# Graph aggregation loop: placement of the parameter-column and centred router-weight preparation among the hot-matrix trips

A Trainium2 kernel in Tile, reviewed for correctness before it was run.

## The reference

~~~python
import numpy as np
import jax
import jax.numpy as jnp
def _softmax(x, axis=-1):
    return jax.nn.softmax(x, axis=axis)
def _gelu(x):
    return jax.nn.gelu(x, approximate=True)
def _silu(x):
    return jax.nn.silu(x)
def _sigmoid(x):
    return jax.nn.sigmoid(x)
def _layernorm(x, axis=-1, eps=1e-05):
    m = jnp.mean(x, axis=axis, keepdims=True)
    v = jnp.var(x, axis=axis, keepdims=True)
    return (x - m) / jnp.sqrt(v + eps)
def _scatter_add(tgt, idx, src, axis=0):
    return tgt.at[idx].add(src)
def _segment_sum(src, seg, n):
    return jax.ops.segment_sum(src, seg, n)
kernel_name = 'mk_gnn_ffn_d1_gnn_r8_b6500b'
def setup_inputs(seed: int=0):
    np.random.seed(seed)
    _w = jnp.asarray
    def _rec_inputs():
        import jax
        import jax.numpy as jnp
        _gk = jax.random.key(seed)
        x = -0.0002928 + 1 * jax.random.normal(jax.random.fold_in(_gk, 1), (2048, 256), jnp.float32)
        _s = jax.random.randint(jax.random.fold_in(_gk, 2), (32768,), 0, 2048, jnp.int32)
        _d = jax.random.randint(jax.random.fold_in(_gk, 3), (32768,), 0, 2048, jnp.int32)
        _loop = jnp.arange(2048, dtype=jnp.int32)
        src = jnp.concatenate([_s, _d, _loop])
        dst = jnp.concatenate([_d, _s, _loop])
        _o = jnp.argsort(dst, stable=True)
        src = src[_o]
        dst = dst[_o]
        edge_weight = 0.000469736 + 0.999927 * jax.random.normal(jax.random.fold_in(_gk, 12), (67584,), jnp.float32)
        node_vec1 = jax.random.uniform(jax.random.fold_in(_gk, 13), (2048, 1), jnp.float32, 0.0, 1)
        return (x, src, dst, edge_weight, node_vec1)
    x, src, dst, edge_weight, node_vec1 = _rec_inputs()
    def _L0_gnn_setup():
        import jax, jax.numpy as jnp
        import numpy as np
        IN_FEATURES = 2048
        OUT_FEATURES = 2048
        NNZ = 125000
        BATCH = 256
        key = jax.random.key(seed)
        k1, k2, k3 = jax.random.split(key, 3)
        x = jax.random.normal(k1, (IN_FEATURES, BATCH), dtype=jnp.float32)
        values = jax.random.normal(k2, (NNZ,), dtype=jnp.float32)
        indices = jax.random.randint(k3, (2, NNZ), 0, OUT_FEATURES, dtype=jnp.int64)
        bias = jnp.zeros((OUT_FEATURES, 1), dtype=jnp.float32)
        return {'x': x, 'values': values, 'indices': indices, 'bias': bias}
    _L0_gnn_all = _L0_gnn_setup()
    _L0_gnn_in = {k: v for k, v in _L0_gnn_all.items() if k in ()}
    del _L0_gnn_all
    def _L0_ffn_setup():
        import jax, jax.numpy as jnp
        import numpy as np
        TOP_K = 2
        LN_EPS = 1e-05
        key = jax.random.key(seed)
        ks = jax.random.split(key, 8)
        B, S, D, E, H = (16, 1024, 256, 8, 1024)
        x = jax.random.normal(ks[0], (B, S, D), dtype=jnp.float32)
        Wr = jax.random.normal(ks[1], (D, E), dtype=jnp.float32) * 0.1
        br = jnp.zeros((E,), dtype=jnp.float32)
        ln_g = jnp.ones((E, D), dtype=jnp.float32)
        ln_b = jnp.zeros((E, D), dtype=jnp.float32)
        W1 = jax.random.normal(ks[2], (E, D, H), dtype=jnp.float32) * (1.0 / np.sqrt(D))
        b1 = jnp.zeros((E, H), dtype=jnp.float32)
        W2 = jax.random.normal(ks[3], (E, H, D), dtype=jnp.float32) * (1.0 / np.sqrt(H))
        b2 = jnp.zeros((E, D), dtype=jnp.float32)
        return {'x': x, 'Wr': Wr, 'br': br, 'ln_g': ln_g, 'ln_b': ln_b, 'W1': W1, 'b1': b1, 'W2': W2, 'b2': b2}
    _L0_ffn_all = _L0_ffn_setup()
    _L0_ffn_in = {k: v for k, v in _L0_ffn_all.items() if k in ('Wr', 'br', 'ln_g', 'ln_b', 'W1', 'b1', 'W2', 'b2')}
    del _L0_ffn_all
    return {'x': x, 'src': src, 'dst': dst, 'edge_weight': edge_weight, 'node_vec1': node_vec1, 'L0_ffn_Wr': _L0_ffn_in['Wr'], 'L0_ffn_br': _L0_ffn_in['br'], 'L0_ffn_ln_g': _L0_ffn_in['ln_g'], 'L0_ffn_ln_b': _L0_ffn_in['ln_b'], 'L0_ffn_W1': _L0_ffn_in['W1'], 'L0_ffn_b1': _L0_ffn_in['b1'], 'L0_ffn_W2': _L0_ffn_in['W2'], 'L0_ffn_b2': _L0_ffn_in['b2']}
def reference(x, src, dst, edge_weight, node_vec1, L0_ffn_Wr, L0_ffn_br, L0_ffn_ln_g, L0_ffn_ln_b, L0_ffn_W1, L0_ffn_b1, L0_ffn_W2, L0_ffn_b2):
    import jax
    import jax.numpy as jnp
    def _L0_gnn_ref(x, values, indices, bias):
        import jax, jax.numpy as jnp
        import numpy as np
        IN_FEATURES = 2048
        OUT_FEATURES = 2048
        NNZ = 125000
        BATCH = 256
        row = indices[0]
        col = indices[1]
        gathered = values[:, None] * x[col]
        out = jax.ops.segment_sum(gathered, row, num_segments=OUT_FEATURES)
        return out + bias
    def _L0_ffn_ref(x, Wr, br, ln_g, ln_b, W1, b1, W2, b2):
        import jax, jax.numpy as jnp
        import numpy as np
        TOP_K = 2
        LN_EPS = 1e-05
        B, S, D = x.shape
        N = B * S
        xt = x.reshape(N, D)
        logits = xt @ Wr + br
        probs = jax.nn.softmax(logits, axis=-1)
        top_p, top_idx = jax.lax.top_k(probs, TOP_K)
        weights = top_p / top_p.sum(axis=-1, keepdims=True)
        mu = xt.mean(axis=-1, keepdims=True)
        var = ((xt - mu) ** 2).mean(axis=-1, keepdims=True)
        xn = (xt - mu) * jax.lax.rsqrt(var + LN_EPS)
        xe = xn[None, :, :] * ln_g[:, None, :] + ln_b[:, None, :]
        h = jax.nn.gelu(jnp.einsum('end,edh->enh', xe, W1) + b1[:, None, :], approximate=False)
        y = jnp.einsum('enh,ehd->end', h, W2) + b2[:, None, :]
        y_tok = jnp.transpose(y, (1, 0, 2))
        sel = jnp.take_along_axis(y_tok, top_idx[:, :, None], axis=1)
        out = (weights[:, :, None] * sel).sum(axis=1)
        return out.reshape(B, S, D)
    edge_index = jnp.stack([src, dst])
    x = x + _L0_gnn_ref(_layernorm(x, axis=-1), edge_weight, edge_index, node_vec1)
    x = x + _L0_ffn_ref(_layernorm(x, axis=-1)[None], L0_ffn_Wr, L0_ffn_br, L0_ffn_ln_g, L0_ffn_ln_b, L0_ffn_W1, L0_ffn_b1, L0_ffn_W2, L0_ffn_b2)[0]
    return x
~~~

## The kernel before

This version deadlocked:

~~~text
DeadlockException: Deadlock detected!
Tile pk_547 (needed by I-549, InstMatmult from kernel.py::411) is waiting for a slot of tag 'pk' (without tag= or offset=, a tile's tag is its name) of pool 'ps_k' (bufs=1); all of that tag's slots are held by pk_528.
If the tiles on a line above must be live at the same time, raise bufs= for their tag or give some of them another tag.
  line 1013, in kernel: with tile.TileContext(nc) as tc:
~~~

Parts that the change does not touch are left out, as marked.

~~~python
from contextlib import ExitStack
from functools import partial
import concourse.bass as bass
import concourse.tile as tile
from concourse import mybir
from concourse._compat import with_exitstack
from concourse.bass import ds
from concourse.masks import make_identity
F32 = mybir.dt.float32
BF16 = mybir.dt.bfloat16
F16 = mybir.dt.float16
I32 = mybir.dt.int32
AF = mybir.ActivationFunctionType
OP = mybir.AluOpType
AX = mybir.AxisListType
PSUM = bass.MemoryType.PSUM
DRAM = bass.MemoryType.DRAM
WAITS = mybir.DependencyInfo(mybir.DependencyClass.Sync, mybir.DependencyReason.DATA)
P = 128
EPS = 1e-5
@with_exitstack
def kernel_body(
# ... lines 23 to 38 left out
):
    nc = tc.nc
    N, D = x.shape
    NE, _, H = W1.shape
    E = src.shape[0]
    NB = N // P
    EJ = E // P
    KD = D // P
    KH = H // P
    GC = 2
    NG = N // GC
    GQ = NG // P
    RK = NB * GC
    GB = P // GC
    GH = GB // 2
    QP = P // RK
    CB = 4
    STEP = E // NG
    BACK = 4 * STEP
    RUN_0 = 2 * BACK + P
    TS = 256
    TT = TS // P
    SURE = (2 * N // P - NE) // TT
    NF = (2 * N // P + NE - 1) // TT
    NU = NF + NE
    DX = D + NE
    RW = D + 4
    AHEAD = 2
    EARLY = 3
    consts = ctx.enter_context(tc.tile_pool(name="consts", bufs=1))
    small = ctx.enter_context(tc.tile_pool(name="small", bufs=2))
    dram = ctx.enter_context(tc.tile_pool(name="dram", bufs=1, space=DRAM))
    gnn = ctx.enter_context(ExitStack())
    xpool = gnn.enter_context(tc.tile_pool(name="xpool", bufs=1))
    acc = consts.tile([P, NB, DX], F32, name="acc")
    xv = x.rearrange("(b p) d -> p b d", p=P)
    xn_sb = xpool.tile([P, NB, DX], F32, name="xn_sb")
    cols_1 = gnn.enter_context(tc.tile_pool(name="cols_1", bufs=CB))
    ps_s = gnn.enter_context(tc.tile_pool(name="ps_s", bufs=2, space=PSUM))
    edges = gnn.enter_context(ExitStack())
    cols_0 = edges.enter_context(tc.tile_pool(name="cols_0", bufs=CB))
    pool = lambda name, bufs, **k: edges.enter_context(tc.tile_pool(name=name, bufs=bufs, **k))
    find = pool("find", 1)
    eps_sb = consts.tile([P, 1], F32, name="eps_sb")
    nc.vector.memset(eps_sb, EPS)
    warm_s = small.tile([P, 1], F32, name="warm_s", bufs=1)
    nc.scalar.activation(warm_s, eps_sb, AF.Sqrt)
    run_0 = find.tile([P, RUN_0], I32, name="run_0")
# ... lines 87 to 91 left out
    first_i = find.tile([P, 1], I32, name="first_i")
    nc.sync.dma_start(first_i, dst.rearrange("(p j) -> p j", p=P)[:, 0:1])
    wr_sb = consts.tile([P, KD, NE], F32, name="wr_sb")
    nv_rows = small.tile([NB, P], F32, name="nv_rows", bufs=1)
    b1_rows = small.tile([NE * KH, P], F32, name="b1_rows", bufs=1)
    g_rows = small.tile([NE * KD, P], F32, name="g_rows", bufs=1)
    be_rows = small.tile([NE * KD, P], F32, name="be_rows", bufs=1)
    br_sb = consts.tile([P, NE], F32, name="br_sb")
# ... lines 100 to 112 left out
    col0 = consts.tile([P, GQ], F32, name="col0")
    nc.gpsimd.iota(col0, pattern=[[GC * P, GQ]], base=0, channel_multiplier=GC,
                   allow_small_or_imprecise_dtypes=True)
    mid = find.tile([P, GQ], F32, name="mid")
    nc.gpsimd.iota(mid[:, 0:1], pattern=[[0, 1]], base=-BACK, channel_multiplier=STEP,
                   allow_small_or_imprecise_dtypes=True)
    iota_p = consts.tile([P, P], F32, name="iota_p")
    nc.gpsimd.iota(iota_p, pattern=[[1, P]], base=0, channel_multiplier=0,
                   allow_small_or_imprecise_dtypes=True)
    ident = consts.tile([P, P], F32, name="ident")
    make_identity(nc, ident)
    colp = consts.tile([P, GQ], F32, name="colp")
    nc.vector.tensor_scalar(colp, col0, 1.0, -0.5, op0=OP.mult, op1=OP.add)
    nc.vector.tensor_scalar(mid[:, 0:1], mid[:, 0:1], 0.0, RUN_0 / 2, op0=OP.max, op1=OP.add)
    col16 = consts.tile([P, GQ], F32, name="col16")
    nc.vector.tensor_scalar(col16, col0, -float(NB), None, op0=OP.mult)
    colm = consts.tile([P, GQ], F32, name="colm")
    nc.vector.tensor_scalar(colm, col0, -1.0, -0.5, op0=OP.mult, op1=OP.add)
    c15 = consts.tile([P, 1], F32, name="c15")
    nc.vector.memset(c15, 1.5)
    ones = consts.tile([P, P], F32, name="ones")
    nc.vector.memset(ones, 1.0)
    iota_b = consts.tile([P, P], BF16, name="iota_b")
    nc.vector.tensor_copy(iota_b, iota_p)
    jp = consts.tile([P, P], I32, name="jp")
    nc.gpsimd.iota(jp, pattern=[[1, P]], base=0, channel_multiplier=-1)
    before = consts.tile([P, P], BF16, name="before")
    nc.vector.tensor_scalar(before, jp, 0.0, None, op0=OP.is_gt)
    ones_b = consts.tile([P, P], BF16, name="ones_b")
    nc.vector.memset(ones_b, 1.0)
    eps2_sb = consts.tile([P, 1], F32, name="eps2_sb")
    nc.vector.memset(eps2_sb, EPS * EPS)
    tok1 = consts.tile([P, NB, 4], F16, name="tok1")
    nc.gpsimd.iota(tok1, pattern=[[P, NB], [0, 4]], base=1, channel_multiplier=1,
                   allow_small_or_imprecise_dtypes=True)
    spare_r = consts.tile([P, TT], F32, name="spare_r")
    nc.gpsimd.iota(spare_r, pattern=[[P, TT]], base=N, channel_multiplier=1,
                   allow_small_or_imprecise_dtypes=True)
    seen = consts.tile([P, NE], F32, name="seen")
    nc.gpsimd.iota(seen, pattern=[[NB, NE]], base=0, channel_multiplier=0,
                   allow_small_or_imprecise_dtypes=True)
    lists = consts.tile([P, P], F32, name="lists")
    slot_e = consts.tile([P, NU], F32, name="slot_e")
    tile_0 = consts.tile([P, TT, NU], F32, name="tile_0")
    slot_i = consts.tile([1, NU + 2], I32, name="slot_i")
    xr_d = dram.tile([N + TS, RW], F32, name="xr_d")
    y_d = dram.tile([N + TS, D], F32, name="y_d")
    cols_d = dram.tile([NE, P, KH + 2 * KD], F32, name="cols_d")
    none = consts.tile([P, RW], F32, name="none")
    nc.vector.memset(none, 0.0)
    nc.vector.memset(none[:, D:D + 2], -1.0)
    iota_h = consts.tile([P, P], F16, name="iota_h")
# ... lines 165 to 168 left out
    used_q = find.tile([P, GQ], F32, name="used_q")
    blk = find.tile([P, GQ], F32, name="blk")
    blk_i = find.tile([P, GQ], I32, name="blk_i")
    at = find.tile([P, GQ], F32, name="at")
    at_i = find.tile([P, GQ], I32, name="at_i")
    def find_blocks(pf, q0, q1):
        less = find.tile([P, GQ, P], F32, name="less")
# ... lines 176 to 183 left out
    def get_run(q):
        runs[q] = find.tile([P, EJ], I32, name="run", bufs=3)
# ... lines 186 to 191 left out
    def count_before(q):
        sign = find.tile([P, RUN_0], BF16, name="sign")
        nc.scalar.activation(sign[:, :runs[q].shape[1]], runs[q], AF.Sign, bias=colp[:, q:q + 1],
                             scale=-1.0, accum_out=at[:, q:q + 1])
    def get_win(q):
# ... lines 197 to 200 left out
        for name, t, dt in (("s", src, I32), ("d", dst, I32), ("w", edge_weight, F32)):
            w = find.tile([P, P], dt, name=f"win_{name}", bufs=3)
            nc.gpsimd.indirect_dma_start(
                out=w,
                out_offset=None,
                in_=one_d(t),
                in_offset=bass.IndirectOffsetOnAxis(ap=at_i[:, q:q + 1], axis=0),
            )
            wins[q].append(w)
    def block_stats(bn, mv, t, blocks):
        for b in blocks:
            nc.vector.bn_stats(bn[:, b, :], t[:, b, :D])
            nc.vector.bn_aggr(mv[:, b, :], bn[:, b, :])
    prep = pool("prep", 2)
    keys = pool("keys", 3)
    hotl = pool("hotl", 2)
    hotr = pool("hotr", 2)
    rowsp = pool("rowsp", 3)
    ps_k = pool("ps_k", 1, space=PSUM)
    ps_a = pool("ps_a", 3, space=PSUM)
    two = lambda t, g, n: t[:, g * GH:(g + 1) * GH, None, :].to_broadcast([P, GH, n // 2, 2])
    pair = lambda n: iota_b[:, None, :n].rearrange("p o (n t) -> p o n t", t=2) \
                                        .to_broadcast([P, GH, n // 2, 2])
    parts = {}
    def low_key(q):
        b_i = prep.tile([P, P], I32, name="b_i")
        nc.vector.tensor_scalar(b_i, wins[q][0], 7, None, op0=OP.arith_shift_right)
        f = prep.tile([P, 2, P], F32, name="f")
        nc.vector.scalar_tensor_tensor(f[:, 0, :], b_i, -float(P), wins[q][0], op0=OP.mult,
                                       op1=OP.add)
        return b_i, f
    def high_key(q, b_i, f):
        cl = prep.tile([P, P], F32, name="cl")
        nc.scalar.activation(cl, wins[q][1], AF.Identity, bias=col16[:, q:q + 1],
                             scale=float(NB))
        nc.vector.tensor_tensor(f[:, 1, :], cl, b_i, OP.add)
    def keys_of(q):
        b_i, f = low_key(q)
        high_key(q, b_i, f)
        return f
    def turn_key(q, f, i):
        if i == 0:
            parts[q] = (keys.tile([P, 2, P, 2], BF16, name="k2"), None,
                        ps_k.tile([P, 3, P], F32, name="pk"))
        k2, _, pk = parts[q]
        nc.tensor.transpose(pk[:, i, :], f[:, i, :], ident)
        nc.scalar.copy(k2[:, i], pk[:, i, :, None].to_broadcast([P, P, 2]))
    def turn_weights(q):
        k2, _, pk = parts[q]
        nc.tensor.transpose(pk[:, 2, :], wins[q][2], ident)
        w2 = keys.tile([P, P, 3, 2], BF16, name="w2")
        nc.scalar.copy(w2[:, :, 0, :], pk[:, 2, :, None].to_broadcast([P, P, 2]))
        parts[q] = (k2, w2, pk[:, 2, :])
    def count_own(q):
        own = prep.tile([P, P], F32, name="own")
        nc.scalar.activation(own, wins[q][1], AF.Abs, bias=colm[:, q:q + 1], scale=1.0)
        nc.scalar.activation(own, own, AF.Relu, bias=c15, scale=-1.0,
                             accum_out=used_q[:, q:q + 1])
    def turn_keys(q, f):
        turn_key(q, f, 0)
        turn_key(q, f, 1)
        turn_weights(q)
        count_own(q)
    def next_part(q, i):
        k2, w2, rest = parts[q]
        r = prep.tile([P, P], F32, name=f"r{i}")
        nc.vector.tensor_tensor(r, rest, w2[:, :, i - 1, 0], OP.subtract)
        nc.scalar.copy(w2[:, :, i, :], r[:, :, None].to_broadcast([P, P, 2]))
        parts[q] = (k2, w2, r)
    def make_hl(n):
        k2, g = parts[n // 4][0], n % 4
        hl = hotl.tile([P, GH, P], BF16, name="hl")
        nc.vector.tensor_tensor(hl.rearrange("p g (n t) -> p g n t", t=2),
                                two(k2[:, 0], g, P), pair(P), OP.is_equal)
        return hl
    def make_eq(n):
        k2, g = parts[n // 4][0], n % 4
        eq = hotr.tile([P, GH, RK], BF16, name="eq")
        nc.vector.tensor_tensor(eq.rearrange("p g (n t) -> p g n t", t=2),
                                two(k2[:, 1], g, RK), pair(RK), OP.is_equal)
        return eq
    def make_hr(n, eq):
        w2, g = parts[n // 4][1], n % 4
        hr = hotr.tile([P, GH, 3, RK], BF16, name="hr")
        w = w2[:, g * GH:(g + 1) * GH].rearrange("p g i t -> p (g i) t")
        nc.vector.tensor_tensor(
            hr.rearrange("p g i (n t) -> p (g i) n t", t=2),
            eq[:, :, None, :].to_broadcast([P, GH, 3, RK]),
            w[:, :, None, :].to_broadcast([P, GH * 3, RK // 2, 2]), OP.mult)
        return hr
    def make_hots(n):
        hl = make_hl(n)
        return hl, make_hr(n, make_eq(n))
    def make_cols(n, hl, hr):
        cb, h = n // 2, n % 2
        if h == 0:
            ads[cb] = dram.tile([P, NB, P], F32, name="ad", bufs=CB)
        ad_v = ads[cb].rearrange("(m j) b r -> (j b) m r", m=GB // QP)
        ar = rowsp.tile([P, GH // QP, P], F32, name="ar")
        for m0 in range(0, GH // QP, 4):
            pa = ps_a.tile([P, 4, P], F32, name="pa")
            for m in range(4):
                for i in range(3):
                    for j in range(QP):
                        g = (m0 + m) * QP + j
                        nc.tensor.matmul(pa[j * RK:(j + 1) * RK, m, :], hr[:, g, i, :],
                                         hl[:, g, :], start=(i == 0), stop=(i == 2),
                                         tile_position=(0, j * RK))
            nc.scalar.copy(ar[:, m0:m0 + 4, :], pa)
        nc.sync.dma_start(ad_v[:, h * GH // QP:(h + 1) * GH // QP, :], ar)
        if h == 1:
            acs[cb] = (cols_0, cols_1)[cb // CB % 2].tile([P, NB, P], F32, name="ac")
            nc.sync.dma_start(acs[cb], ads[cb])
    def dense(g, b):
        pa = ps_s.tile([P, 2, 512], F32, name="py1")
        for i in range(2):
            for c in range(CB):
                nc.tensor.matmul(pa[:, i, :DX], acs[g * CB + c][:, b + i, :],
                                 xn_sb[:, g * CB + c, :], start=(c == 0), stop=(c == CB - 1))
        return b, pa
    def add(b, pa):
        nc.vector.tensor_add(acc[:, b:b + 2, :], acc[:, b:b + 2, :], pa[:, :, :DX])
    ads, acs = {}, {}
    ET = mybir.EngineType
    ALL = {ET.DVE, ET.Pool, ET.PE, ET.Activation, ET.SP}
    with tc.manual_schedule(engines=ALL):
        bn = small.tile([P, NB, 6], F32, name="bn", bufs=1)
        mv = small.tile([P, NB, 2], F32, name="mv", bufs=1)
        count_before(0)
        get_win(0)
        first = find.tile([P, 1], F32, name="first")
        nc.vector.tensor_copy(first, first_i)
        diag = find.tile([P, P], F32, name="diag")
        nc.vector.tensor_scalar(diag, ident, first, None, op0=OP.mult)
        pf = ps_s.tile([P, 2, 512], F32, name="py1")[:, 0, :P]
        nc.tensor.matmul(pf, ones, diag, start=True, stop=True)
        find_blocks(pf, 1, GQ)
        get_run(1)
        get_run(2)
        get_run(3)
        b_i, f = low_key(0)
        turn_key(0, f, 0)
        block_stats(bn, mv, acc, range(0, 1))
        high_key(0, b_i, f)
        turn_key(0, f, 1)
        hl = make_hl(0)
        turn_weights(0)
        next_part(0, 1)
        eq = make_eq(0)
        next_part(0, 2)
        block_stats(bn, mv, acc, range(1, 2))
        hots = {0: (hl, make_hr(0, eq))}
        count_before(1)
        count_own(0)
        get_win(1)
        late = []
        NH = 2 * NB
        for n in range(NH):
            q = n // 4
            if n + 1 < NH:
                hots[n + 1] = make_hots(n + 1)
            f = None
            if n == 1:
                f = keys_of(1)
                fq = 1
            if n == 2:
                next_part(1, 1)
                next_part(1, 2)
            if n % 4 == 0 and q + 1 < GQ:
                if q + 2 < GQ:
                    count_before(q + 2)
                if q:
                    next_part(q + 1, 1)
            elif n % 4 == 1 and q + 1 < GQ:
                if q + 2 < GQ:
                    get_win(q + 2)
                    if q + 4 < GQ:
                        get_run(q + 4)
                if q:
                    next_part(q + 1, 2)
            elif n % 4 == 3 and q + 2 < GQ:
                f = keys_of(q + 2)
                fq = q + 2
            for p in late:
                add(*p)
            late = []
            make_cols(n, *hots.pop(n))
            g, k = divmod(n - 2 * CB - 1, 2 * CB)
            if g >= 0 and k < 2 * CB - 1:
                for b in range(2 * k, 2 * k + (4 if k == 2 * CB - 2 else 2), 2):
                    late.append(dense(g, b))
            if f is not None:
                turn_keys(fq, f)
            if n < 4:
                block_stats(bn, mv, acc, range(max(4 * n, 2), 4 * n + 4))
            if n == 3:
                sd = small.tile([P, NB], F32, name="sd", bufs=1)
                nc.scalar.activation(sd, mv[:, :, 1], AF.Sqrt, bias=eps_sb, scale=1.0)
                rs = small.tile([P, NB], F32, name="rs", bufs=1)
                nc.vector.reciprocal(rs, sd)
                shift = small.tile([P, NB], F32, name="shift", bufs=1)
                nc.vector.scalar_tensor_tensor(shift, mv[:, :, 0], -1.0, rs, op0=OP.mult,
                                               op1=OP.mult)
            if n == 1:
                tr = ps_k.tile([P, 3, P], F32, name="pk").rearrange("p a b -> p (a b)")
                nt = NE * KH + 2 * NE * KD + NB
                cols = consts.tile([P, nt], F32, name="cols")
                o = 0
                for rows in (b1_rows, g_rows, be_rows, nv_rows):
                    m = rows.shape[0]
                    nc.tensor.transpose(tr[:, o:o + m], rows, ident[:m, :m])
                    o += m
                for k in range(KD):
                    nc.tensor.matmul(tr[:, nt:nt + NE], ones, wr_sb[:, k, :], start=(k == 0),
                                     stop=(k == KD - 1))
                nc.scalar.copy(cols, tr[:, :nt])
                nv_c = cols[:, NE * (KH + 2 * KD):]
                by_e = consts.tile([P, NE, KH + 2 * KD], F32, name="by_e")
                o = 0
                for lo, m in ((0, KH), (KH, KD), (KH + KD, KD)):
                    nc.vector.tensor_copy(by_e[:, :, lo:lo + m],
                                          cols[:, o:o + NE * m].rearrange("p (e n) -> p e n", n=m))
                    o += NE * m
                nc.sync.dma_start(cols_d.rearrange("e p c -> p e c"), by_e)
                wc = consts.tile([P, KD, NE], F32, name="wc")
                nc.vector.scalar_tensor_tensor(
                    wc, tr[:, None, nt:nt + NE].to_broadcast([P, KD, NE]), -1.0 / D, wr_sb,
                    op0=OP.mult, op1=OP.add)
            if 4 <= n < 8:
                for b in range(4 * (n - 4), 4 * (n - 3)):
                    nc.scalar.activation(xn_sb[:, b, :D], acc[:, b, :D], AF.Identity,
                                         bias=shift[:, b:b + 1], scale=rs[:, b:b + 1])
            if 6 <= n < 10:
                b0 = 4 * (n - 6)
                pl = ps_s.tile([P, 2, 512], F32, name="py1")
                for b in range(4):
                    for k in range(KD):
                        nc.tensor.matmul(pl[:, 0, b * NE:(b + 1) * NE], xT[:, 2 * b + k, :],
                                         wc[:, k, :], start=(k == 0), stop=(k == KD - 1))
                nc.scalar.copy(xn_sb[:, b0:b0 + 4, D:],
                               pl[:, 0, :4 * NE].rearrange("p (b e) -> p b e", e=NE))
            if 5 <= n < 9:
                b0 = 4 * (n - 5)
                pt = ps_s.tile([P, 2, 512], F32, name="py1").rearrange("p a (b r) -> p (a b) r",
                                                                       r=P)
                for b in range(4):
                    for k in range(KD):
                        nc.tensor.transpose(pt[:, 2 * b + k, :],
                                            xn_sb[:, b0 + b, k * P:(k + 1) * P], ident)
                xT = rowsp.tile([P, GH // QP, P], F32, name="ar")
                nc.scalar.copy(xT, pt)
            if 6 <= n < 10:
                for b in range(4 * (n - 6), 4 * (n - 5)):
                    nc.scalar.activation(acc[:, b, :D], acc[:, b, :D], AF.Identity,
                                         bias=nv_c[:, b:b + 1], scale=1.0)
            if n == 10:
                less_m = small.tile([P, NB], F32, name="less_m", bufs=1)
                nc.vector.scalar_tensor_tensor(less_m, mv[:, :, 0], -1.0, nv_c, op0=OP.mult,
                                               op1=OP.subtract)
                nc.vector.tensor_tensor(acc[:, :, D:], xn_sb[:, :, D:],
                                        sd[:, :, None].to_broadcast([P, NB, NE]), OP.mult)
                nc.sync.dma_start(xr_d[N:, :].rearrange("(t p) c -> p t c", p=P),
                                  none[:, None, :].to_broadcast([P, TT, RW]))
                nc.sync.dma_start(y_d[N:, :].rearrange("(t p) d -> p t d", p=P),
                                  none[:, None, :D].to_broadcast([P, TT, D]))
            if n == NH - 3:
                used = small.tile([P, 1], F32, name="used", bufs=1)
                nc.vector.tensor_reduce(used, used_q, AX.X, OP.add)
                used_i = small.tile([1, 1], I32, name="used_i", bufs=1)
                pu = ps_k.tile([P, 3, P], F32, name="pk")[:, 0, :1]
                nc.tensor.matmul(pu, ones, used, start=True, stop=True)
                nc.vector.tensor_copy(used_i, pu[0:1, :])
        for p in late:
            add(*p)
        late = []
    edges.close()
    _, (n_used,) = nc.values_load_multi_w_load_instructions(
        used_i, min_val=0, max_val=E,
        skip_runtime_bounds_check_because="a count of edges",
    )
    xn_d = dram.tile([N, DX], F32, name="xn_d")
    last_g = NB // CB - 1
    with tc.If(n_used < E):
        nc.sync.dma_start(xn_d.rearrange("(b p) d -> p b d", p=P), xn_sb)
        nc.sync.dma_start(acc[:, :, :D], xv)
        for b in range(NB):
            nc.vector.tensor_scalar(acc[:, b, :D], acc[:, b, :D], nv_c[:, b:b + 1], None,
                                    op0=OP.add)
        nc.vector.tensor_tensor(acc[:, :, D:], xn_sb[:, :, D:],
                                sd[:, :, None].to_broadcast([P, NB, NE]), OP.mult)
        for c in range(CB):
            nc.vector.memset(acs[last_g * CB + c], 0.0)
        by_tile = lambda t: t.rearrange("(t p o) -> t p o", p=P, o=1)
        with tc.tile_pool(name="any", bufs=2) as anyp, tc.tile_pool(
            name="ps_any", bufs=2, space=PSUM
        ) as ps_any:
            off = anyp.tile([P, NB], F32, name="off", bufs=1)
            nc.gpsimd.iota(off, pattern=[[-P, NB]], base=0, channel_multiplier=0,
                           allow_small_or_imprecise_dtypes=True)
            with tc.For_i(0, E // P, 1) as t:
                cells = []
                for name, a, dt in (("s_t", src, I32), ("d_t", dst, I32),
                                    ("w_t", edge_weight, F32)):
                    cell = anyp.tile([P, 1], dt, name=name)
                    nc.sync.dma_start(cell, by_tile(a)[ds(t, 1)].rearrange("t p o -> (t p) o"))
                    cells.append(cell)
                s_t, d_t, w_t = cells
                g = anyp.tile([P, DX], F32, name="g")
                nc.gpsimd.indirect_dma_start(
                    out=g,
                    out_offset=None,
                    in_=xn_d[:, :],
                    in_offset=bass.IndirectOffsetOnAxis(ap=d_t, axis=0),
                )
                s_f = anyp.tile([P, 1], F32, name="s_f")
                nc.vector.tensor_copy(s_f, s_t)
                s_b = anyp.tile([P, NB], F32, name="s_b")
                nc.vector.tensor_scalar(s_b, off, s_f, None, op0=OP.add)
                for b in range(NB):
                    hot = anyp.tile([P, P], F32, name="hot")
                    nc.vector.tensor_scalar(hot, iota_p, s_b[:, b:b + 1], w_t, op0=OP.is_equal,
                                            op1=OP.mult)
                    ps = ps_any.tile([P, DX], F32, name="ps")
                    nc.tensor.matmul(ps, hot, g, start=True, stop=True)
                    nc.vector.tensor_add(acc[:, b, :], acc[:, b, :], ps)
    right = lambda name, bufs, **k: ctx.enter_context(
        tc.tile_pool(name=name, bufs=bufs, side="right", reuse_waits="tile", **k))
    NA = 10
    wpool = right("wpool", 1)
    slotp = right("slot", 2)
    ps_x = ctx.enter_context(tc.tile_pool(name="ps_x", bufs=1, side="right", space=PSUM))
    ps_r = ctx.enter_context(tc.tile_pool(name="ps_r", bufs=1, side="right", space=PSUM))
    route_s = ctx.enter_context(ExitStack())
    route = route_s.enter_context(
        tc.tile_pool(name="route", bufs=2, side="right", reuse_waits="tile"))
    def new_set(pool, i, n=TT):
        return (
            pool.tile([P, n, RW], F32, name=f"xs{i}"),
            pool.tile([P, KD, H], F32, name=f"w1_{i}"),
            pool.tile([P, KH, D], F32, name=f"w2_{i}"),
            pool.tile([P, KH + 2 * KD], F32, name=f"ec{i}"),
            pool.tile([P, D], F32, name=f"b2_{i}"),
        )
    def new_head(pool, i, n=TT):
        return (
            pool.tile([P, KD, n * P], F32, name=f"xeT{i}"),
            pool.tile([P, n], F32, name=f"wt{i}"),
            pool.tile([P, n, D], F32, name=f"b2w{i}"),
        )
    class Slot:
        def __init__(self, i, n, set_, to, head_, early=False):
            self.i, self.n, self.set, self.to, self.head, self.early = i, n, set_, to, head_, early
    sets = [new_set(wpool, i) for i in range(AHEAD + 1)]
    tos = [wpool.tile([P, TT], I32, name=f"to_i{i}") for i in range(AHEAD + 8)]
    heads = [new_head(wpool, i) for i in range(2)]
    LAST = SURE - EARLY - 2
    whole = []
    for i in range(EARLY + NF):
        k = i - EARLY if i - EARLY < LAST else i - EARLY + 2
        if k < NF:
            whole.append(Slot(k if i >= EARLY else i, TT, i % len(sets), i % (AHEAD + 2), i % 2,
                              i < EARLY))
    finals = [Slot(LAST + i, TT, 3 + i, AHEAD + 2 + i, 2 + i) for i in range(2)]
    halves = [Slot(NF + i, 1, 5 + i if i < 2 else (i - 2) % 3, AHEAD + 4 + i % 4, 4 + i % 2)
              for i in range(NE)]
    with tc.manual_schedule(engines=ALL - {ET.Pool}):
        listed = ps_r.tile([P, 2, P], F32, name="listed")
        counts = ps_r.tile([P, 4, 16, NE], F32, name="counts")
        lists_0 = route.tile([P, P], F32, name="lists_0", bufs=1)
        squares = route.tile([P, NB], F32, name="squares", bufs=1)
        def square(b):
            sq = route.tile([P, D], F32, name="sq")
            nc.scalar.activation(sq, acc[:, b, :D], AF.Square, bias=less_m[:, b:b + 1], scale=1.0,
                                 accum_out=squares[:, b:b + 1])
        def batch(i, b, n):
            return {"i": i, "b": b, "n": n, "full": [P, n, NE]}
        def wide(s, t):
            return t[:, :, None].to_broadcast(s["full"])
        def roots(s):
            s["sd"] = sd2 = route.tile([P, 2, s["n"]], F32, name=f"sd2{s['i']}", bufs=1)
            sq = squares[:, s["b"]:s["b"] + s["n"]]
            nc.scalar.activation(sd2[:, 0, :], sq, AF.Sqrt, bias=eps_sb, scale=1.0 / D)
            nc.scalar.activation(sd2[:, 1, :], sq, AF.Sqrt, bias=eps2_sb, scale=(1.0 + EPS) / D)
        def scales(s):
            b0 = s["b"]
            s["r"] = r = route.tile([P, 2, s["n"]], F32, name=f"r{s['i']}", bufs=1)
            nc.vector.reciprocal(r, s["sd"])
            ms = route.tile([P, s["n"]], F32, name=f"ms{s['i']}", bufs=1)
            nc.vector.tensor_mul(ms, less_m[:, b0:b0 + s["n"]], r[:, 1, :])
            s["rec"] = rec = route.tile([P, s["n"], RW], F32, name=f"rec{s['i']}", bufs=1)
            for j in range(s["n"]):
                nc.scalar.activation(rec[:, j, :D], acc[:, b0 + j, :D], AF.Identity,
                                     bias=ms[:, j:j + 1], scale=r[:, 1, j:j + 1])
            nc.sync.dma_start(y_d[:N, :].rearrange("(b p) d -> p b d", p=P)[:, b0:b0 + s["n"], :],
                              acc[:, b0:b0 + s["n"], :D])
        def logits(s):
            s["z"] = z = route.tile(s["full"], F32, name=f"z{s['i']}", bufs=1)
            nc.vector.tensor_mul(z, acc[:, s["b"]:s["b"] + s["n"], D:], wide(s, s["r"][:, 0, :]))
            nc.vector.tensor_add(z, z, br_sb[:, None, :].to_broadcast(s["full"]))
            s["top"] = route.tile([P, 2, s["n"]], F32, name=f"top{s['i']}", bufs=1)
            s["hit"] = route.tile([P, s["n"], 2, NE], F32, name=f"hit{s['i']}", bufs=1)
        def best(s, i):
            top, hit, rec, z = s["top"], s["hit"], s["rec"], s["z"]
            io = iota_p[:, None, :NE].to_broadcast(s["full"])
            nc.vector.tensor_reduce(top[:, i, :], z, AX.X, OP.max)
            other = route.tile(s["full"], F32, name=f"other{s['i']}", bufs=1)
# ... lines 607 to 614 left out
        def count(s):
            hit = s["hit"]
            s["sel"] = sel = route.tile(s["full"], BF16, name=f"sel{s['i']}", bufs=1)
            nc.vector.tensor_add(sel, hit[:, :, 0, :], hit[:, :, 1, :])
            seen_b = route.tile([P, NE], BF16, name=f"seen_b{s['i']}", bufs=1)
            nc.vector.tensor_copy(seen_b, seen)
            s["seen"] = seen_b
            more = route.tile([P, NE], F32, name=f"more{s['i']}", bufs=1)
            nc.vector.tensor_reduce(more, sel.rearrange("p b e -> p e b"), AX.X, OP.add)
            nc.vector.tensor_add(seen, seen, more)
            s["seen_t"] = seen_t = route.tile([P, NE], BF16, name=f"seen_t{s['i']}", bufs=1)
# ... lines 626 to 637 left out
        def shares(s):
            top = s["top"]
            s["odds"] = e = route.tile([P, s["n"]], F32, name=f"e{s['i']}", bufs=1)
            nc.vector.tensor_sub(e, top[:, 1, :], top[:, 0, :])
            nc.scalar.activation(e, e, AF.Exp)
        def set_shares(s):
            e, rec = s["odds"], s["rec"]
            both = route.tile([P, s["n"]], F32, name=f"both{s['i']}", bufs=1)
# ... lines 646 to 650 left out
        def places(s):
            at_e = route.tile([P, s["n"], 2, NE], F32, name=f"at_e{s['i']}", bufs=1)
            nc.vector.tensor_tensor(at_e, s["hit"],
                                    s["pc"][:, :, None, :].to_broadcast([P, s["n"], 2, NE]), OP.mult)
            place = route.tile([P, s["n"] * 2], F32, name=f"place{s['i']}", bufs=1)
            nc.vector.tensor_reduce(place, at_e.rearrange("p b i e -> p (b i) e"), AX.X, OP.add)
            place_i = route.tile([P, s["n"] * 2], I32, name=f"place_i{s['i']}", bufs=1)
            nc.vector.tensor_copy(place_i, place)
            spots_i = route.tile([P, 2, s["n"] * 2], I32, name=f"spots_i{s['i']}", bufs=1)
            nc.vector.tensor_scalar(spots_i[:, 0], place_i, P - 1, None, op0=OP.bitwise_and)
            nc.vector.tensor_scalar(spots_i[:, 1], place_i, 7, None, op0=OP.arith_shift_right)
            s["spots"] = spots = route.tile([P, 2, s["n"] * 2, 2], F16, name=f"spots{s['i']}", bufs=1)
            nc.vector.tensor_copy(spots, spots_i[:, :, :, None].to_broadcast([P, 2, s["n"] * 2, 2]))
        def enlist(s):
# ... lines 665 to 668 left out
            in_lo = route.tile([P, 2 * NA, P], F16, name="in_lo", bufs=1)[:, :n, :]
            nc.vector.tensor_tensor(split(in_lo), s["spots"][:, 0, :, None, :].to_broadcast(hot),
                                    each, OP.is_equal)
            in_hi = route.tile([P, 2 * NA, P], F16, name="in_hi", bufs=1)[:, :n, :]
# ... lines 673 to 684 left out
        def choose(s):
            pos = route.tile([P, NA], F32, name="pos", bufs=1)
# ... lines 687 to 693 left out
        def choose_rows(s):
            pt = ps_x.tile([P, KD, TS], F32, name="px")
# ... lines 696 to 701 left out
        def early(ps):
            nc.vector.tensor_tensor(flags[:, 1:1 + EARLY], ps[:, :EARLY], enough[:, :EARLY],
                                    OP.is_ge)
            tk = route.tile([P, EARLY, TT], F32, name="tk_0", bufs=1)
# ... lines 706 to 708 left out
            to = route.tile([P, EARLY, TT], F32, name="to_0", bufs=1)
# ... lines 710 to 717 left out
        def slots(ps):
            small_t = lambda name, dt=F32: route.tile([P, NE], dt, name=name, bufs=1)
# ... lines 720 to 725 left out
            tiles = route.tile([P, NE + 1], F32, name="tiles", bufs=1)
            nc.vector.tensor_copy(tiles[:, :NE], tiles_i)
            n_of = route.tile([P, 2, NE], F32, name="n_of", bufs=1)
# ... lines 729 to 733 left out
            upto = route.tile([P, 2, NE], F32, name="upto", bufs=1)
            skip = route.tile([P, 2, NE], F32, name="skip", bufs=1)
# ... lines 736 to 742 left out
            past = route.tile([P, NU, NE - 1], F32, name="past", bufs=1)
# ... lines 744 to 758 left out
            skipped = route.tile([P, NU], F32, name="skipped", bufs=1)
# ... lines 760 to 770 left out
        over = route.tile([P, NE], F32, name="over", bufs=1)
        nc.gpsimd.iota(over, pattern=[[-N, NE]], base=P - 1, channel_multiplier=0,
                       allow_small_or_imprecise_dtypes=True)
        enough = route.tile([P, NE], F32, name="enough", bufs=1)
        nc.gpsimd.iota(enough, pattern=[[N, NE]], base=TS, channel_multiplier=0,
                       allow_small_or_imprecise_dtypes=True)
        flags = route.tile([P, 1 + NE + 1], F32, name="flags", bufs=1)
        nc.vector.memset(flags, 0.0)
        place1 = route.tile([P, TS], F32, name="place1", bufs=1)
        nc.gpsimd.iota(place1, pattern=[[1, TS]], base=1, channel_multiplier=0,
                       allow_small_or_imprecise_dtypes=True)
        chosen = route.tile([P, NA, TS], F32, name="chosen", bufs=1)
# ... lines 783 to 798 left out
        def load_slot(s):
            e = ds(offs[s.i], 1)
            tk = slotp.tile([P, TT], F32, name="tk")
            for t in range(s.n):
                pick = slotp.tile([P, P], F32, name="pick", bufs=1)
# ... lines 804 to 806 left out
            to = slotp.tile([P, TT], F32, name="to")
# ... lines 808 to 813 left out
        def head(s):
            xs = sets[s.set][0]
            pt = ps_x.tile([P, KD, TS], F32, name="px")
# ... lines 817 to 829 left out
        def set_weights(s):
# ... lines 831 to 833 left out
            mine = slotp.tile([P, TT, 2], F32, name="mine")[:, :s.n, :]
            nc.vector.tensor_scalar(mine, xs[:, :s.n, D:D + 2], expert, None, op0=OP.is_equal)
            wr = slotp.tile([P, TT, 2], F32, name="wr")[:, :s.n, :]
# ... lines 837 to 840 left out
        def layer_1(s, between={}):
            xs, w1, w2, ec, b2r = sets[s.set]
            xeT = heads[s.head][0]
            hT = slotp.tile([P, KH, TS], F32, name="hT")
            for c in range(KH):
                if c in between:
                    between[c]()
                ph = ps_h.tile([P, TS], F32, name="ph")[:, :s.n * P]
# ... lines 849 to 854 left out
        def layer_2(s, hT, put, between={}):
            w2 = sets[s.set][2]
            xeT, wt, b2w = heads[s.head]
            for t in range(s.n):
                if t in between:
                    between[t]()
                py = ps_y.tile([P, D], F32, name="py")
# ... lines 862 to 864 left out
                ys = slotp.tile([P, D], F32, name="ys", bufs=4)
# ... lines 866 to 900 left out
        NP = NB // 2
        first_b, last_b = batch(0, 0, NA), batch(1, NA, NB - NA)
        warm = route.tile([P, 1], F32, name="warm", bufs=1)
# ... lines 904 to 924 left out
        ps_h = ctx.enter_context(tc.tile_pool(name="ps_h", bufs=3, space=PSUM))
        ps_y = ctx.enter_context(tc.tile_pool(name="ps_y", bufs=2, space=PSUM))
# ... lines 927 to 960 left out
        more_w = ctx.enter_context(tc.tile_pool(name="more_w", bufs=1, reuse_waits="tile"))
        sets += [new_set(more_w, i, TT if i < 5 else 1) for i in range(3, 7)]
        heads += [new_head(more_w, i, TT if i < 4 else 1) for i in range(2, 6)]
        y_rows = [more_w.tile([P, TT, D], F32, name=f"y_rows{i}") for i in range(2)]
# ... lines 965 to 998 left out
_INS = ["x", "src", "dst", "edge_weight", "node_vec1", "L0_ffn_Wr", "L0_ffn_br", "L0_ffn_ln_g",
        "L0_ffn_ln_b", "L0_ffn_W1", "L0_ffn_b1", "L0_ffn_W2", "L0_ffn_b2"]
def kernel(**inputs):
# ... lines 1002 to 1006 left out
    for name in _INS:
        a = np.ascontiguousarray(inputs[name])
        arrays[f"in_{name}"] = a
        args.append(nc.dram_tensor(f"in_{name}", a.shape, mybir.dt.from_np(a.dtype),
                                   kind="ExternalInput").ap())
    args.append(nc.dram_tensor("out_0", (2048, 256), F32, kind="ExternalOutput").ap())
# ... lines 1013 to 1017 left out
~~~

## The change

The edge loop runs in hand-set order on all engines. It overlaps the one-hot matmuls with the first layer norm, the router projection and the transposing of the bias and gain rows. The change prepares `cols`, `by_e` and `wc` in trip 0 rather than trip 1. Their scratch tile `tr` then takes the single `pk` slot between the key tiles of window 0 and window 1.

~~~diff
--- before.py
+++ after.py
@@ -400,9 +400,9 @@
                 nc.vector.reciprocal(rs, sd)
                 shift = small.tile([P, NB], F32, name="shift", bufs=1)
                 nc.vector.scalar_tensor_tensor(shift, mv[:, :, 0], -1.0, rs, op0=OP.mult,
                                                op1=OP.mult)
-            if n == 1:
+            if n == 0:
                 tr = ps_k.tile([P, 3, P], F32, name="pk").rearrange("p a b -> p (a b)")
                 nt = NE * KH + 2 * NE * KD + NB
                 cols = consts.tile([P, nt], F32, name="cols")
                 o = 0
~~~

## The check

The check is the build for the chip, then a run in the instruction-level simulator with its race detector on. The run must end, and the outputs must be finite and agree with the reference within bounds. The ways it can end:

A. it passes
B. a data race: two accesses to the same memory (SBUF, PSUM or DRAM) that nothing orders, a PSUM bank conflict among them
C. a semaphore race: a wait that different increments can meet, or an increment or clear that is not ordered with a wait and can change what the wait sees
D. deadlock or hang: instructions wait on each other for ever, whether the build finds the cycle, the simulator stops, or the run times out
E. NaN or inf turns up in an output or on the way
F. wrong values: finite, but they differ from the reference by more than the check allows
G. a read of memory that was never written or still holds another tile's data, or an access out of bounds
H. the build refuses the kernel: no space, an operand or instruction that the hardware rules do not allow, or a check of the builder such as low-precision accumulation
I. the chip stops the program with an error

## The review, before the run

Sizes: NB = 16, GQ = 8, CB = 4, NH = 32, D = 256, DX = 264.

**The `pk` slot (bufs=1).**
- `pk` of window 0 is last read by `next_part(0, 1)`, before the loop. `next_part(0, 2)` reads `r1`, not PSUM.
- Trip 0 calls no `turn_keys`, so `tr` can take the slot. Its last reader is the `wc` instruction in the same block.
- Trip 1 then allocates `pk` for window 1. `next_part(1, 1)` reads it in trip 2, and window 2 allocates in trip 3.
- Later windows allocate at n = 7, 11, 15, 19 and 23, each released by `next_part(q + 1, 1)` one trip later. `pu` at n = 29 finds the slot free.
- The reported cycle is gone.

**Other slots, safe.**
- `run` (3): run 4 at n = 1 replaces run 1, which was counted before the loop.
- `win_*` (3): window 3 at n = 5 replaces window 0.
- `k2`/`w2` (3): window 3 at n = 7 replaces window 0, last read at n = 2.
- `hl`, `eq`, `hr` (2): each is consumed by `make_cols` or `make_hr` before its slot returns.
- `ar`/`xT` (3): `xT` from trip n is read in trip n + 1 before its slot comes round again.
- `py1` (2): at n = 9 one dense result and `pl` fit. The double dense at k = 6 is added at the start of the next trip, or after the loop for the last one.
- `ac`: the tile for cb = 8 at n = 17 follows the last `dense(0, ...)` at n = 15.

**PSUM.** Banks are 4 (`ps_s`) + 1 (`ps_k`) + 3 (`ps_a`) = 8. `tr` uses 112 + 8 of 384 columns. Its accumulation groups run one after another, so a bank-wide clear by `start` harms no open group.

**Inputs of the moved block.** The row tiles, `wr_sb`, `ident` and `ones` are all declared before the loop. `nv_c` and `wc` are first used at n = 6.

**Layer norm chain.** Statistics finish at n = 3. `xn_sb[:, b, :D]` is written at n = 4..7, and its router columns at n = 6..9. `dense(0, ...)` from n = 9 reads blocks 0..3, which are complete by n = 6.

**Router columns of `acc`: least trusted.**
- `g, k = divmod(n - 2 * CB - 1, 2 * CB)` gives (0, 0) at n = 9, so `dense(0, 0)` joins `late` there.
- At n = 10, `for p in late: add(*p)` runs near the top of the trip. It executes `nc.vector.tensor_add(acc[:, b:b + 2, :], acc[:, b:b + 2, :], pa[:, :, :DX])` over all 264 columns of blocks 0 and 1.
- The only visible first write of columns 256..263 is `nc.vector.tensor_tensor(acc[:, :, D:], xn_sb[:, :, D:], ...)` under `if n == 10:`, later in the same trip. The visible input view `xv` has only D columns.
- Both instructions are on the Vector engine, whose order is fixed by `manual_schedule`. The add therefore reads eight never-written columns per block, which the simulator holds as NaN, and writes NaN back.
- The later assignment makes the columns finite again, but it discards group 0's contribution to the logits of 256 tokens. An omitted memset of `acc` would remove the NaN and leave wrong routing.
- The build stopped at the earlier deadlock, so the previous version never ran this.

**Numerics otherwise.** Three BF16 parts carry each weight. `sd * (xn @ wc)` is the right seed for the router columns.

The likely first sign is the simulator meeting NaN at the n = 10 add. It might instead be reported as an uninitialised read, or only as wrong values if intermediates are not checked.

A 0.12, B 0.03, C 0.01, D 0.06, E 0.41, F 0.14, G 0.20, H 0.02, I 0.01

Forecast: E

## The result

The version read memory that it had not written, or went out of bounds.

~~~text
RuntimeError: Attempt to read data for sbuf tensor acc_66 (id: 6) accessed memory that's partially uninitialized
~~~

## The repair

A later version passed the same check. Against the failing version:

~~~diff
--- before.py
+++ after.py
@@ -447,19 +447,19 @@
                     for k in range(KD):
                         nc.tensor.transpose(pt[:, 2 * b + k, :],
                                             xn_sb[:, b0 + b, k * P:(k + 1) * P], ident)
                 xT = rowsp.tile([P, GH // QP, P], F32, name="ar")
                 nc.scalar.copy(xT, pt)
             if 6 <= n < 10:
                 for b in range(4 * (n - 6), 4 * (n - 5)):
                     nc.scalar.activation(acc[:, b, :D], acc[:, b, :D], AF.Identity,
                                          bias=nv_c[:, b:b + 1], scale=1.0)
-            if n == 10:
+            if n == 9:
                 less_m = small.tile([P, NB], F32, name="less_m", bufs=1)
                 nc.vector.scalar_tensor_tensor(less_m, mv[:, :, 0], -1.0, nv_c, op0=OP.mult,
                                                op1=OP.subtract)
                 nc.vector.tensor_tensor(acc[:, :, D:], xn_sb[:, :, D:],
                                         sd[:, :, None].to_broadcast([P, NB, NE]), OP.mult)
                 nc.sync.dma_start(xr_d[N:, :].rearrange("(t p) c -> p t c", p=P),
                                   none[:, None, :].to_broadcast([P, TT, RW]))
                 nc.sync.dma_start(y_d[N:, :].rearrange("(t p) d -> p t d", p=P),
                                   none[:, None, :D].to_broadcast([P, TT, D]))
~~~

## Why

**The fault.** `acc` has DX = 264 columns per block, which are D = 256 features and NE = 8 router columns. `block_stats` and the `AF.Identity` activations touch only `:D`. The first write of the router columns in the printed code is the seed:

`nc.vector.tensor_tensor(acc[:, :, D:], xn_sb[:, :, D:],`

In the failing version it stands under `if n == 10:`, in the second half of trip 10.

The dense products start earlier. With CB = 4, `g, k = divmod(n - 2 * CB - 1, 2 * CB)` at n = 9 is divmod(0, 8) = (0, 0). Trip 9 therefore puts `dense(0, 0)` into `late`. Trip 10 runs `for p in late:` and `add(*p)` before `make_cols`, and so before the seed. That add is

`nc.vector.tensor_add(acc[:, b:b + 2, :], acc[:, b:b + 2, :], pa[:, :, :DX])`

with b = 0. It reads all 264 columns of blocks 0 and 1. Columns 256 to 263 have no writer yet, while columns 0 to 255 hold features. This fits "partially uninitialized" in a read of `acc_66`.

Both instructions run on the Vector engine in code order, and the seed writes what the add reads. No scheduling could put the seed first.

**What it would have done to the numbers.** The seed assigns and does not add. Coming after the first add, it would have erased the group 0 contribution to the router columns of blocks 0 and 1, which are 256 tokens. Only this one add is early. The next one, from `dense(0, 2)`, runs in trip 11, after the seed.

**The repair.** The line `if n == 9:` puts the seed into trip 9. Its inputs are ready there. `xn_sb[:, b0:b0 + 4, D:]` is written in trips 6 to 9, and the trip 9 copy of blocks 12 to 15 stands before the seed in the code. `sd` comes from trip 3. The first `add` still runs in trip 10, so it now reads seeded columns and accumulates onto them. This cures the fault. A memset of `acc` would have satisfied the read check but left the lost contribution in place (not run).

**What has nothing to do with it.** The same block also moves `less_m` and the two DMAs that fill the tail rows of `xr_d` and `y_d`. None of them touches `acc`. `less_m` needs only `mv` and `nv_c`, which are ready long before. They move because they share the block.

The reviewed change, from `n == 1` to `n == 0`, did not create this fault. It removed the deadlock over the `pk` slot. The earlier version carried the same order of add and seed, but its build stopped on the deadlock, so the simulator never reached it.

**Not settled.** The message names the tensor, not the instruction or trip. That the reader is the add of trip 10 follows from the code and from the repair, which moves only this block. How far the finite results would have strayed was not run.

## On a chip

It would do harm on a chip as well. The early add would work on whatever bytes lie in the eight columns, and the later seed would then overwrite them without the group 0 term, so the router logits of 256 tokens would be wrong, and nothing in the printed code would report it. This rests on the code and was not run on a chip.

## The review in hindsight

The review named the cause, both lines and the trip, and it counted the first `late` entry correctly. It then chose E and gave G 0.20. The step that went wrong is the last clause of: "The add therefore reads eight never-written columns per block, which the simulator holds as NaN, and writes NaN back."

It assumed there that the read would be allowed and that the NaN would be what is noticed. Its own sentence already describes a read of memory never written. That read happens before any result exists, and here, on a direct operand of the add, it is the earliest event at which a check can stop the run. Choosing the letter by that earliest event would have given G. The review kept this open with "It might instead be reported as an uninitialised read".

The deciding step was to compare the column range of the add with the only visible first write of those columns, and then to place both within trip 10. The `pk` analysis was also borne out: the run got past the build.

## What to carry to other kernels

When a build error such as a deadlock is repaired, check the code behind it as if it were new, because the simulator has not run that version. In a hand-ordered loop, count the trip and the place within the trip of the first accumulation into a buffer, and compare it with the write that seeds the buffer. Compare column ranges too: a tile can be filled in most columns and still be unwritten in a few that a full-width add reads. Repair the order; clearing the buffer is no substitute, since a seed that assigns after an add throws the add away.
